# A change to a kernel

A Trainium2 kernel in raw Bass. Each change is traced through the code before it is run; then its result is given, and at the end why.

## The inputs

The reference program's inputs, by name, type and shape:

~~~text
x: float32 [3125, 64]
src: int32 [100000]
dst: int32 [100000]
edge_attr_32: float32 [100000, 32]
L0_gnn_u: float32 [64, 32]
L0_gnn_W1: float32 [160, 32]
L0_gnn_b1: float32 [32]
L0_gnn_W2: float32 [32, 32]
L0_gnn_b2: float32 [32]
L0_gnn_W3: float32 [32, 32]
L0_gnn_b3: float32 [32]
L0_gnn_W4: float32 [160, 32]
L0_gnn_b4: float32 [32]
L0_gnn_W5: float32 [32, 32]
L0_gnn_b5: float32 [32]
L0_gnn_W6: float32 [32, 64]
L0_gnn_b6: float32 [64]
L1_gnn_Wq0: float32 [64, 64]
L1_gnn_bq0: float32 [64]
L1_gnn_Wk0: float32 [64, 64]
L1_gnn_bk0: float32 [64]
L1_gnn_Wv0: float32 [64, 64]
L1_gnn_bv0: float32 [64]
L1_gnn_Ws0: float32 [64, 64]
L1_gnn_bs0: float32 [64]
L1_gnn_ln0_g: float32 [64]
L1_gnn_ln0_b: float32 [64]
L1_gnn_Wq: float32 [3, 64, 64]
L1_gnn_bq: float32 [3, 64]
L1_gnn_Wk: float32 [3, 64, 64]
L1_gnn_bk: float32 [3, 64]
L1_gnn_Wv: float32 [3, 64, 64]
L1_gnn_bv: float32 [3, 64]
L1_gnn_Ws: float32 [3, 64, 64]
L1_gnn_bs: float32 [3, 64]
L1_gnn_ln_g: float32 [3, 64]
L1_gnn_ln_b: float32 [3, 64]
L2_gnn_W1: float32 [4, 4]
L2_gnn_W2: float32 [16, 16]
L2_gnn_epsilons: float32 [4]
L2_gnn_mlp1_w: float32 [16, 128]
L2_gnn_mlp1_b: float32 [16]
L2_gnn_mlp2_w: float32 [6, 16]
L2_gnn_mlp2_b: float32 [6]
L3_gnn_attn_w: float32 [128, 1]
L3_gnn_lin_w: float32 [64, 128]
L3_gnn_lin_b: float32 [64]
~~~

## The kernel

This version passes the check below. Parts that the changes do not touch are left out, as marked.

~~~python
from contextlib import ExitStack, contextmanager
import numpy as np
import concourse.bass as bass
from concourse import mybir
from concourse.alu_op_type import AluOpType as ALU
F32 = mybir.dt.float32
I32 = mybir.dt.int32
U32 = mybir.dt.uint32
BF16 = mybir.dt.bfloat16
ACT = mybir.ActivationFunctionType
AX = mybir.AxisListType
ds = bass.ds
P = 128
N = 3125
# ... lines 15 to 75 left out
def chunked(dram, lo=0, hi=NP):
    return dram[lo:hi, :].rearrange("(c p) f -> p c f", p=P)
# ... lines 78 to 91 left out
def setup_phase(nc, io, dram, keep):
    with phase(nc, "su") as ph:
# ... lines 94 to 120 left out
        away, has = ph.sb("away", [P, NC]), ph.sb("has", [P, NC])
# ... lines 122 to 171 left out
        def _(pool):
# ... lines 173 to 196 left out
            for n, (lo, hi) in enumerate(COLUMNS):
                pool.wait_ge(idx_ready, n + 1)
                for c in range(lo, hi):
# ... lines 200 to 238 left out
        def _(dve):
# ... lines 240 to 264 left out
            for lo, hi in COLUMNS:
                for c in range(lo, hi):
                    s.do(dve.tensor_scalar(hits[:, :], tile_last[:, :], keep["nid"][:, c:c + 1], None, ALU.is_le, ALU.add,
                                           accum_out=bound_tile[:, c:c + 1]))
                s.do(dve.tensor_scalar(bound_tile[:, lo:hi], bound_tile[:, lo:hi], float(T - 1), None, ALU.min))
                dve.tensor_copy(bound_idx[:, lo:hi], bound_tile[:, lo:hi]).then_inc(idx_ready, 1)
# ... lines 271 to 278 left out
            def window_ends(lo, hi):
                for c in range(lo, hi):
# ... lines 281 to 296 left out
            s.do(dve.tensor_scalar(has[:, :], keep["degree"][:, :], 0.0, None, ALU.is_gt))
            s.do(dve.tensor_tensor(bound_tile[:, :], bound_tile[:, :], has[:, :], ALU.mult))
# ... lines 299 to 314 left out
def message_phase(nc, io, dram, keep):
    with phase(nc, "ms") as ph:
# ... lines 317 to 373 left out
        def _(sp):
# ... lines 375 to 398 left out
            with sp.Fori(0, CB // 2):
                for u in range(2):
# ... lines 401 to 412 left out
                    for lo, hi in ((0, 112), (112, ND5 * HI)):
                        sp.dma_start(prefix[lo:hi, ds(first, 4 * PB), :], sums[u][lo:hi, :, :]).then_inc(sums_st[u], 16)
# ... lines 415 to 536 left out
        def _(pe):
# ... lines 538 to 545 left out
            def counts(b, k):
# ... lines 547 to 558 left out
            def body(it, counting, last):
                for u in range(2):
                    b = it * 2 + u
                    if counting:
                        counts(b, 0)
# ... lines 564 to 568 left out
                    if counting:
                        counts(b, 1)
# ... lines 571 to 575 left out
                    if counting:
                        counts(b, 2)
# ... lines 578 to 580 left out
                    if counting:
                        counts(b, 3)
# ... lines 583 to 647 left out
def node_phase(nc, io, dram, keep):
    with phase(nc, "nd") as ph:
# ... lines 650 to 654 left out
        has, inv = ph.sb("has", [P, NC]), ph.sb("inv", [P, NC])
# ... lines 656 to 691 left out
        def _(dve):
# ... lines 693 to 700 left out
            s.do(dve.tensor_scalar(has[:, :], keep["degree"][:, :], 0.0, None, ALU.is_gt))
            s.do(dve.tensor_tensor(inv[:, :], inv[:, :], has[:, :], ALU.mult))
# ... lines 703 to 713 left out
            dve.tensor_tensor(cat[:, :, F + M:P], runs[:, :, M:2 * M], spread(has[:, :], M), ALU.mult).then_inc(joined, 1)
# ... lines 715 to 753 left out
SW = 512
# ... lines 755 to 759 left out
HALVES = [(0, 3 * SW), (3 * SW, N)]
AUG = F + 1
assert NG == 7 and NS == 4
class Softmax:
    def __init__(self, nc, ph, dram, l, ring, buffers, unroll, ahead, counts=False, by_scalar=(0, 2, 4, 6), by_vector=(1, 3, 5), whole=True):
        self.l, self.ring, self.buffers, self.unroll, self.ahead, self.counts = l, ring, buffers, unroll, ahead, counts
# ... lines 766 to 768 left out
        self.logs_d = dram["logs"].rearrange("(c p) s -> c p s", p=P)
        self.logs = [ph.sb(f"logs{k}", [P, NP]) for k in range(buffers)]
# ... lines 771 to 773 left out
        self.sums = ph.sb("sums", [P, NP if whole else ring * P])
        self.fold = ph.sb("fold", [P, F])
        self.parts = ph.sb("parts", [P, 2 * NC])
        if whole:
            self.den = ph.sb("den_all", [P, NC])
        self.peaks = ph.sb("peaks", [P, NS])
        self.neg = [ph.sb(f"neg{u}", [P, 1]) for u in range(unroll)]
        self.pa = ph.ps("pa", [P, 8, SW])
        self.flat = self.pa[:, :, :].rearrange("p b n -> p (b n)")
        self.logs_in = [ph.sem(f"logs_in{k}") for k in range(buffers)]
        if counts:
            self.tiny = ph.sb("tiny", [P, 1])
            self.before = [ph.sb(f"before{u}", [P, NP]) for u in range(2)]
            self.prefix_d = dram["prefix"]
            self.counted, self.logged, self.evened = (ph.sem(n) for n in ("counted", "logged", "evened"))
            self.upto_in = [ph.sem(f"upto_in{k}") for k in range(buffers)]
            self.before_in = [ph.sem(f"before_in{u}") for u in range(2)]
            self.stored = [ph.sem(f"stored{k}") for k in range(buffers)]
        self.ready, self.peaked, self.negated, self.exped, self.turned_es, self.even, self.odd, self.weighed, self.summed = (
            ph.sem(n) for n in ("ready", "peaked", "negated", "exped", "turned_es", "even", "odd", "weighed", "summed"))
        self.folded = ph.sem("folded")
    def loop(self, eng, body):
        if self.counts:
            for c in range(NC):
                body(c, c)
            return
        turns = (NC - self.ahead) // self.unroll
        with eng.Fori(0, turns) as it:
            for i in range(self.unroll):
                body(it * self.unroll + i, i)
        for c in range(turns * self.unroll, NC):
            body(c, c)
    def has(self, c):
        return type(c) is not int or c < NC
    def load(self, sp, meanwhile=lambda: None):
        n = self.buffers
        if self.counts:
            meanwhile()
            for c in range(NC):
                sp.wait_ge(self.evened, c * 2 + 2)
                sp.dma_start(self.logs_d[c], self.logs[c % n][:, 0:N]).then_inc(self.stored[c % n], 16)
            for k in range(n):
                sp.wait_ge(self.stored[k], 16 * len(range(k, NC, n)))
            return
        for k in range(n):
            sp.dma_start(self.logs[k][:, 0:N], self.logs_d[k]).then_inc(self.logs_in[k], 16)
        meanwhile()
        used, done = (sp.alloc_register(f"{name}{self.l}") for name in ("logs_used", "chunks_done"))
        sp.reg_mov(used, 0)
        sp.reg_mov(done, 0)
        def again(k):
            sp.reg_add(used, used, NS)
            sp.reg_add(done, done, 1)
            n_used, n_done = sp.snap(used), sp.snap(done)
            sp.wait_ge(self.ready, 1)
            sp.wait_ge(self.peaked, n_used)
            sp.dma_start(self.logs[k][:, 0:N], self.logs_d[n_done + (n - 1)]).then_inc(self.logs_in[k], 16)
        with sp.Fori(0, (NC - n) // n):
            for k in range(n):
                again(k)
        for c in range((NC - n) // n * n, NC):
            if c + n < NC:
                again(c % n)
    def pool_counts(self, pool, upto, before, after):
        def gather(c):
            k = c % self.buffers
            if c >= self.buffers:
                pool.wait_ge(self.peaked, (c - self.buffers + 1) * NS)
                pool.wait_ge(self.stored[k], 16 * (c // self.buffers))
            pool.indirect_dma_start(self.logs[k][:, :], None, self.prefix_d,
                                    bass.IndirectOffsetOnAxis(upto[:, c:c + 1].bitcast(U32), 0)).then_inc(self.upto_in[k], 16)
            if c >= 2:
                pool.wait_ge(self.counted, c - 1)
            pool.indirect_dma_start(self.before[c % 2][:, :], None, self.prefix_d,
                                    bass.IndirectOffsetOnAxis(before[:, c:c + 1].bitcast(U32), 0)).then_inc(self.before_in[c % 2], 16)
        for c in range(NC):
            gather(c)
            after(c)
    def vector_counts(self, dve, c):
        dve.wait_ge(self.upto_in[c % self.buffers], 16 * (c // self.buffers + 1))
# ... lines 854 to 862 stand in the diff
        dve.wait_ge(self.logged, c * 2 + h + 1)
        part = self.logs[c % self.buffers][:, HALVES[h][0]:HALVES[h][1]]
        dve.scalar_tensor_tensor(part, part, OFF, part, ALU.mult, ALU.min).then_inc(self.evened, 1)
    def turn(self, pe, ident, c, i, g):
        if g in (0, 3):
            pe.wait_ge(self.exped, c * 2 + (2 if g else 1))
        for j, (k, m) in enumerate(GROUPS[g]):
            ins = pe.transpose(self.pa[0:m, 4 + g % 3, P * j:P * j + P], self.xs[i % self.ring][:, P * k:P * k + m], ident)
        ins.then_inc(self.turned_es, 1)
    def apply(self, pe, c, i, w):
        if w == 0:
            pe.wait_ge(self.summed, c + 1)
        if w == NG - 1:
            pe.reg_add(self.evens, self.evens, len(self.by_scalar))
            n = pe.snap(self.evens)
            pe.wait_ge(self.ready, 1)
            pe.wait_ge(self.even, n)
        elif w in self.by_vector:
            pe.wait_ge(self.odd, c * len(self.by_vector) + self.by_vector.index(w) + 1)
        else:
            pe.wait_ge(self.even, c * len(self.by_scalar) + self.by_scalar.index(w) + 1)
        for k, m in GROUPS[w]:
            lo = F * (k % 2)
            ins = pe.matmul(self.pa[lo:lo + F, 7, 0:P], self.v[0:m, k, :], self.esT[0:m, k, :],
                            start=(k < 2), stop=(k >= NC - 2), tile_position=(0, lo))
        if w == NG - 1:
            ins.then_inc(self.weighed, 1)
    def fold_sums(self, pe, weight):
        for c in range(NC):
            if c == NC - 1:
                pe.wait_ge(self.summed, NC + 1)
            ins = pe.matmul(self.flat[:, F * c:F * c + F], self.sums[:, P * c:P * c + P], weight, start=True, stop=True)
        ins.then_inc(self.folded, 1)
    def group(self, g):
        k, m = GROUPS[g][0]
        n = len(GROUPS[g])
        return self.esT[0:m, k:k + n, :].rearrange("p k n -> p (k n)"), self.pa[0:m, 4 + g % 3, 0:P * n]
    def scalar_even(self, act, c, g):
        act.wait_ge(self.turned_es, c * NG + g + 1)
        to, of = self.group(g)
        act.activation(to, of, ACT.Copy).then_inc(self.even, 1)
    def scalar_exp(self, act, c, i, h):
        if h == 0:
            act.wait_ge(self.negated, c + 1)
        part = self.xs[i % self.ring][:, HALVES[h][0]:HALVES[h][1]]
        act.activation(part, part, ACT.Exp, bias=self.neg[i % self.unroll][:, 0:1],
                       accum_out=self.parts[:, ds(c * 2 + h, 1)]).then_inc(self.exped, 1)
    def vector_counters(self, dve):
        self.loads, self.blocks = dve.alloc_register(f"loads{self.l}"), dve.alloc_register(f"blocks{self.l}")
        dve.reg_mov(self.loads, 0)
        dve.reg_mov(self.blocks, 0)
    def tensor_counter(self, pe):
        self.evens = pe.alloc_register(f"evens{self.l}")
        pe.reg_mov(self.evens, 0)
    def vector_peak(self, dve, c, i, b, scores, scored):
        xs, logs = self.xs[i % self.ring], self.logs[i % self.buffers]
        lo, m = PAIRS[b]
        if b == 0:
            dve.wait_ge(self.ready, 1)
            if self.counts:
                dve.wait_ge(self.evened, c * 2 + 2)
            else:
                if i % self.buffers == 0:
                    dve.reg_add(self.loads, self.loads, 16)
                n_in = dve.snap(self.loads)
                dve.wait_ge(self.ready, 1)
                dve.wait_ge(self.logs_in[i % self.buffers], n_in)
        dve.reg_add(self.blocks, self.blocks, 1)
        n = dve.snap(self.blocks)
        dve.wait_ge(self.ready, 1)
        dve.wait_ge(scored, n)
        dve.tensor_tensor_reduce(xs[:, lo:lo + m], scores(b, lo, m), logs[:, lo:lo + m],
                                 1.0, -3e38, ALU.add, ALU.max, self.peaks[:, b:b + 1]).then_inc(self.peaked, 1)
    def vector_neg(self, dve, c, i):
        neg = self.neg[i % self.unroll]
        dve.wait_ge(self.peaked, (c + 1) * NS)
        dve.tensor_reduce(neg[:, :], self.peaks[:, :], AX.X, ALU.max).then_inc(self.dv, 1)
        dve.wait_ge(self.dv, c + 1)
        dve.tensor_scalar(neg[:, :], neg[:, :], -1e29, -1.0, ALU.max, ALU.mult).then_inc(self.negated, 1)
    def vector_odd(self, dve, c, g):
        dve.wait_ge(self.turned_es, c * NG + g + 1)
        to, of = self.group(g)
        dve.tensor_copy(to, of).then_inc(self.odd, 1)
    def vector_out(self, dve, c, i):
        dve.wait_ge(self.weighed, c + 1)
        dve.tensor_copy(self.sums[:, ds(c * P, P)], self.pa[:, 7, 0:P]).then_inc(self.summed, 1)
    def scalar_out(self, act, c):
        act.wait_ge(self.weighed, c + 1)
        act.activation(self.sums[:, ds(c * P, P)], self.pa[:, 7, 0:P], ACT.Copy).then_inc(self.summed, 1)
    def scalar_sums(self, act, c, i):
        lo = P * (i % self.ring)
        act.wait_ge(self.weighed, c + 1)
        act.activation(self.sums[:, lo:lo + P], self.pa[:, 7, 0:P], ACT.Copy).then_inc(self.summed, 1)
    def vector_fold(self, dve, ident):
        dve.tensor_tensor(self.fold[:, :], ident[:, 0:F], ident[:, F:P], ALU.add)
    def vector_mean(self, dve, s, out):
        dve.wait_ge(self.exped, 2 * NC)
        s.do(dve.tensor_reduce(self.den[:, :], self.parts[:, :].rearrange("p (c h) -> p c h", h=2), AX.X, ALU.add))
        s.do(dve.tensor_scalar(self.den[:, :], self.den[:, :], 1e-30, None, ALU.max))
        s.do(dve.reciprocal(self.den[:, :], self.den[:, :]))
        dve.wait_ge(self.folded, 1)
        s.mark(dve.tensor_tensor(out, self.flat[:, 0:NC * F].rearrange("p (c f) -> p c f", f=F), spread(self.den[:, :]), ALU.mult))
def conv_weights(ctx, nc, k):
    def sb(name, shape):
        return ctx.enter_context(nc.sbuf_tensor(f"conv{k}_{name}", shape, F32))
    return {"q": sb("wq", [AUG, 2 * F]), "k": sb("wk", [AUG, F]), "vs": sb("wvs", [AUG, 2 * F]),
            "gain": sb("gain", [P, F]), "offset": sb("offset", [P, F])}
CONV_LOADS = 12
def load_conv_weights(sp, io, w, l, weighted):
    if l == 0:
        W = {k: io[f"L1_gnn_W{k}0"] for k in "qkvs"}
        B = {k: io[f"L1_gnn_b{k}0"] for k in "qkvs"}
        g_d, b_d = io["L1_gnn_ln0_g"], io["L1_gnn_ln0_b"]
    else:
        W = {k: io[f"L1_gnn_W{k}"][l - 1] for k in "qkvs"}
        B = {k: io[f"L1_gnn_b{k}"][l - 1, :] for k in "qkvs"}
        g_d, b_d = io["L1_gnn_ln_g"][l - 1, :], io["L1_gnn_ln_b"][l - 1, :]
    for to, columns in ((w["k"], "k"), (w["q"], "qq"), (w["vs"], "vs")):
        for n, of in enumerate(columns):
            sp.dma_start(to[0:F, F * n:F * n + F], W[of]).then_inc(weighted, 16)
            sp.dma_start(to[F:AUG, F * n:F * n + F], row(B[of])).then_inc(weighted, 16)
    sp.dma_start(w["gain"][:, :], row(g_d).to_broadcast([P, F])).then_inc(weighted, 16)
    sp.dma_start(w["offset"][:, :], row(b_d).to_broadcast([P, F])).then_inc(weighted, 16)
def conv_phase(nc, io, dram, keep, l):
    with phase(nc, f"c{l}") as ph:
        weights = keep["conv"][l % 2]
        kT, qT = ph.sb("kT", [P, NP]), ph.sb("qT", [P, NP])
        q_st = [ph.sb(f"q_st{u}", [P, P]) for u in range(3)]
        res = ph.sb("res", [P, NC, F])
        sm = Softmax(nc, ph, dram, l, ring=3, buffers=3, unroll=3, ahead=2, counts=(l == 0), whole=False)
        joined, scaled = ph.sb("joined", [P, 3, F]), ph.sb("scaled", [P, F])
        den, stats, moments = ph.sb("den", [P, 1]), ph.sb("stats", [P, 6]), ph.sb("moments", [P, 3, 2])
        variance, last_variance, power = (ph.sb(n, [P, 1]) for n in ("variance", "last_variance", "power"))
        rstd = [ph.sb(f"rstd{u}", [P, 1]) for u in range(3)]
        last_stats, last_moments, last_rstd = ph.sb("last_stats", [P, 6]), ph.sb("last_moments", [P, 2]), ph.sb("last_rstd", [P, 1])
        sm.dv = ph.sem("peak_steps")
        v, pa, flat = sm.v, sm.pa, sm.flat
        hT = sm.esT[:, :, :].rearrange("p k n -> p (k n)")
        (blank, weighted, turned, flipped_even, flipped_odd, q_made, k_made, vs_made, q_out, k_even, k_odd, vs_out, staged, scored,
         dv, spread_known, guarded, rooted, halved, read_back, last_known, last_rooted, finished) = (ph.sem(n) for n in (
             "blank", "weighted", "turned", "flipped_even", "flipped_odd", "q_made", "k_made", "vs_made", "q_out", "k_even", "k_odd",
             "vs_out", "staged", "scored", "dv", "spread_known", "guarded", "rooted", "halved", "read_back", "last_known",
             "last_rooted", "finished"))
        block = ph.block()
        h = keep["x"] if l == 0 else keep["h"]
# ... lines 1008 to 1065 left out
        def _(pe):
# ... lines 1067 to 1145 left out
                if type(c) is int and c + 3 >= NC:
                    pe.wait_ge(sm.peaked, NC * NS)
                pe.matmul(pa[:, 3, 0:F], sm.sums[:, P * (i % 3):P * (i % 3) + P], sm.fold[:, :], start=True, stop=True).then_inc(sm.folded, 1)
            def body(c, i, earlier):
                def look(b):
                    if sm.has(c + 2):
                        scores(c + 2, i + 2, b)
                def turn(g):
                    sm.turn(pe, keep["ident"][:, :], c, i, g)
                def apply(g):
                    sm.apply(pe, c, i, g)
                turn(0)
                turn(1)
                turn(2)
                look(0)
                if i:
                    pe.wait_ge(read_back, c)
                look(1)
                apply(0)
                apply(1)
                turn(3)
                turn(4)
                apply(2)
                turn(5)
                apply(3)
                turn(6)
                look(2)
                look(3)
                if i:
                    fold(earlier(1), i - 1)
                apply(4)
                apply(5)
                apply(6)
            loop(pe, body)
            pe.wait_ge(sm.summed, NC + 1)
            fold(NC - 1, NC - 1)
        @block.vector
        def _(dve):
            if l == 0:
                dve.memset(sm.tiny[:, :], 1e-18)
            sm.vector_fold(dve, keep["ident"])
            dve.sem_inc(sm.ready, 1)
            for g in (1, 3, 5):
                lo, m = BANKS[g]
                dve.wait_ge(turned, g + 1)
                dve.tensor_copy(hT[0:F, lo:lo + m], pa[0:F, g, 0:m]).then_inc(flipped_odd, 1)
            for g in (1, 3, 5):
                lo, m = BANKS[g]
                dve.wait_ge(k_made, g + 1)
                dve.tensor_copy(kT[F:P, lo:lo + m], pa[F:P, g, 0:m]).then_inc(k_odd, 1)
            sm.vector_counters(dve)
            if l == 0:
                for c in range(3):
                    sm.vector_counts(dve, c)
                for c in range(2):
                    for hf in range(2):
                        sm.vector_logs(dve, c, hf)
            def of_pair(b, lo, m):
                return flat[:, 2 * SW * (b % 2):2 * SW * (b % 2) + m]
            def values(g):
                k, n = GROUPS[g][0][0], len(GROUPS[g])
                vs = pa[:, VS_BANK[g], 0:P * n].rearrange("p (c f) -> p c f", f=P)
                dve.wait_ge(vs_made, g + 1)
                dve.tensor_copy(v[:, k:k + n, :], vs[:, :, 0:F])
                if l:
                    dve.tensor_tensor(res[:, k:k + n, :], vs[:, :, F:P], h[:, k:k + n, :], ALU.add).then_inc(vs_out, 1)
                else:
                    dve.tensor_copy(res[:, k:k + n, :], vs[:, :, F:P]).then_inc(vs_out, 1)
            for b in range(NS):
                sm.vector_peak(dve, 0, 0, b, of_pair, scored)
            sm.vector_neg(dve, 0, 0)
            sm.vector_peak(dve, 1, 1, 0, of_pair, scored)
            sm.vector_peak(dve, 1, 1, 1, of_pair, scored)
            values(0)
            values(1)
            sm.vector_peak(dve, 1, 1, 2, of_pair, scored)
            values(2)
            values(3)
            sm.vector_peak(dve, 1, 1, 3, of_pair, scored)
            sm.vector_neg(dve, 1, 1)
# ... lines 1226 to 1232 stand in the diff
            PER = JOIN + FINISH + SETTLE
            def stage_steps(c, part):
                if type(c) is int and c < 0:
                    return Steps(dve, dv, 0)
                return Steps(dve, dv, c * PER + (JOIN, JOIN + FINISH, PER + JOIN - SETTLE, JOIN + FINISH)[part])
            def chunk(t, c):
                return t[:, ds(c, 1), :].rearrange("p o f -> p (o f)")
            def join(c, i, s):
                a, m = joined[:, i % 3, :], moments[:, i % 3, :]
                dve.wait_ge(sm.ready, 1)
                dve.wait_ge(sm.exped, c * 2 + 2)
                s.do(dve.tensor_scalar(den[:, :], sm.parts[:, ds(c * 2, 1)], sm.parts[:, ds(c * 2 + 1, 1)], 1e-30, ALU.add, ALU.max))
                s.do(dve.reciprocal(den[:, :], den[:, :]))
                dve.wait_ge(sm.folded, c + 1)
                s.do(dve.scalar_tensor_tensor(a, pa[:, 3, 0:F], den[:, 0:1], chunk(res, c), ALU.mult, ALU.add))
                dve.sem_inc(read_back, 1)
                s.do(dve.bn_stats(stats[:, :], a))
                dve.sem_inc(halved, 1)
                dve.bn_aggr(m, stats[:, :]).then_inc(spread_known, 1)
            def finish(c, i, s):
                a, m = joined[:, i % 3, :], moments[:, i % 3, :]
                dve.wait_ge(spread_known, c + 1)
                s.do(dve.scalar_tensor_tensor(a, a, m[:, 0:1], weights["gain"][:, :], ALU.subtract, ALU.mult))
                dve.wait_ge(rooted, c + 1)
                s.do(dve.scalar_tensor_tensor(a, a, rstd[i % 3][:, 0:1], weights["offset"][:, :], ALU.mult, ALU.add))
                if l < 3:
                    s.mark(dve.tensor_scalar(chunk(keep["h"], c), a, 0.0, None, ALU.max))
                    return
                s.do(dve.scalar_tensor_tensor(scaled[:, :], a, 0.0, chunk(keep["x"], c), ALU.max, ALU.add))
                s.do(dve.bn_stats(last_stats[:, :], scaled[:, :]))
                dve.sem_inc(halved, 1)
                dve.bn_aggr(last_moments[:, :], last_stats[:, :]).then_inc(last_known, 1)
            def settle(c, s):
                dve.wait_ge(last_rooted, c + 1)
                dve.wait_ge(last_known, c + 1)
                s.mark(dve.tensor_scalar(chunk(keep["x"], c), scaled[:, :], last_moments[:, 0:1], last_rstd[:, 0:1], ALU.subtract, ALU.mult))
            def body(c, i, earlier):
                def peak(b):
# ... lines 1271 to 1283 stand in the diff
                peak(2)
# ... lines 1285 to 1297 stand in the diff
            if l == 3:
                settle(NC - 2, stage_steps(NC - 2, 2))
            finish(NC - 1, NC - 1, stage_steps(NC - 1, 0))
            if l == 3:
                settle(NC - 1, stage_steps(NC - 1, 3))
        @block.scalar
        def _(act):
            for g in (0, 2, 4, 6):
                lo, m = BANKS[g]
                act.wait_ge(turned, g + 1)
                act.activation(hT[0:F, lo:lo + m], pa[0:F, g, 0:m], ACT.Copy).then_inc(flipped_even, 1)
            def q_rows(g):
                lo, m = BANKS[g]
                act.wait_ge(q_made, g + 1)
                act.activation(qT[:, lo:lo + m], pa[:, Q_BANK[g], 0:m], ACT.Copy, scale=float(F) ** -0.5).then_inc(q_out, 1)
            def stage(c, i):
                act.activation(q_st[i % 3][:, :], qT[:, ds(c * P, P)], ACT.Copy).then_inc(staged, 1)
            q_rows(0)
            act.wait_ge(q_out, 1)
            stage(0, 0)
            for g in (0, 2, 4, 6):
                lo, m = BANKS[g]
                act.wait_ge(k_made, g + 1)
                act.activation(kT[0:F, lo:lo + m], pa[0:F, g, 0:m], ACT.Copy).then_inc(k_even, 1)
            stage(1, 1)
            stage(2, 2)
            if l == 0:
                for c in range(3):
                    sm.scalar_logs(act, c)
            for g in range(1, NG):
                q_rows(g)
            act.wait_ge(q_out, NG)
            for hf in range(2):
# ... lines 1331 to 1338 stand in the diff
                    stage(c + 3, i + 3)
                if sm.has(c + 1):
                    sm.scalar_exp(act, c + 1, i + 1, 0)
                sm.scalar_even(act, c, 4)
                sm.scalar_even(act, c, 6)
# ... lines 1344 to 1349 stand in the diff
WS = 2 * H16 + F
SB = 8
TB = 4 * SB
HB = QT // SB
SBLK = SB * P
RING = 3
TURN = 2 * RING
assert HB % TURN == 1 and HB > TURN
assert NC <= TB and HB % 2 == 1 and HB * SB == QT and 2 * H16 == M
TAB_LOADS = 10
AHEAD = 2
def table_weights(ctx, nc):
    def sb(name, shape):
        return ctx.enter_context(nc.sbuf_tensor(f"tab_{name}", shape, F32))
    return {"w1": sb("w1", [F, D4]), "w2": sb("w2", [F, H16]), "mix": sb("mix", [F, 2 * H16 + F])}
def load_table_weights(sp, io, w, weighted):
    for d in range(D4):
        lo = H16 * d
        sp.dma_start(w["w1"][lo:lo + H16, :], io["L2_gnn_W1"][:, d:d + 1].rearrange("a b -> b a").to_broadcast([H16, D4]), allow_slow_non_contiguous=True).then_inc(weighted, 16)
        sp.dma_start(w["w2"][lo:lo + H16, :], io["L2_gnn_W2"].rearrange("a b -> b a"), allow_slow_non_contiguous=True).then_inc(weighted, 16)
    sp.dma_start(w["mix"][:, 0:H16], io["mlp1_T"][0:F, :]).then_inc(weighted, 16)
    sp.dma_start(w["mix"][:, H16:2 * H16], io["mlp1_T"][F:2 * F, :]).then_inc(weighted, 16)
class SheafFirst:
    def __init__(self, ph):
        self.got_s = ph.sb("got_s1", [P, TB, WS])
        self.st_src = ph.sb("st_src1", [P, SB, 4], I32)
        self.got, self.staged = ph.sem("got1"), ph.sem("staged1")
    def stage(self, dve, keep):
        dve.tensor_copy(self.st_src[:, :, :].rearrange("p i k -> p k i"),
                        keep["src"][:, :].rearrange("p (k t) -> p k t", k=4)[:, :, 0:SB]).then_inc(self.staged, 1)
    def gather(self, pool, dram, lo, hi):
        pool.wait_ge(self.staged, 1)
        for i in range(lo, hi):
            for k in range(4):
                pool.indirect_dma_start(
                    self.got_s[:, 4 * i + k, :], None, dram["sheaf_src"],
                    bass.IndirectOffsetOnAxis(self.st_src[:, i, k:k + 1].bitcast(U32), 0)).then_inc(self.got, 16)
def sheaf_tables_phase(nc, io, dram, keep):
    with phase(nc, "st") as ph:
        xT = ph.sb("xT", [F, NP])
        same, of_block = ph.sb("same", [F, H16]), ph.sb("of_block", [F, D4])
        w1x, w2x = ph.sb("w1x", [F, D4, H16]), ph.sb("w2x", [F, D4, H16])
        both, full = ph.sb("both", [F, 2 * H16 + F]), ph.sb("full", [F, 2 * H16 + F])
        root = ph.sb("root", [P, NC])
        heads = ph.sb("heads", [P, M])
        pt = ph.ps("pt", [P, 8, SW])
        turned, even, odd, made, halved, tabled, rooted, dv, built, combined, stored, spread_in, heads_in = (ph.sem(n) for n in (
            "turned", "even", "odd", "made", "halved", "tabled", "rooted", "dv", "built", "combined", "stored", "spread", "heads_in"))
        block = ph.block()
        src_tab, dst_tab, first, weights = keep["src_tab"], keep["dst_tab"], keep["first_block"], keep["tab"]
        SPLIT = 4
        WIDE = 2 * H16 + F
        @block.sync
        def _(sp):
            lo = 4 * SPLIT
            sp.wait_ge(tabled, SPLIT)
            sp.dma_start(chunked(dram["table_dst"], 0, P * lo), dst_tab[:, 0:lo, :]).then_inc(stored, 16)
            sp.dma_start(chunked(dram["sheaf_src"], 0, P * lo), src_tab[:, 0:lo, :]).then_inc(stored, 16)
            sp.wait_ge(tabled, NG)
            sp.dma_start(chunked(dram["table_dst"], P * lo), dst_tab[:, lo:NC, :]).then_inc(stored, 16)
            sp.dma_start(chunked(dram["sheaf_src"], P * lo), src_tab[:, lo:NC, :]).then_inc(stored, 16)
            sp.wait_ge(stored, 64)
        @block.gpsimd
        def _(pool):
            def scatter(c):
                pool.indirect_dma_start(dram["spread"], bass.IndirectOffsetOnAxis(keep["first_idx"][:, c:c + 1].bitcast(U32), 0),
                                        dst_tab[:, c, :], None).then_inc(spread_in, 16)
            for g in range(NG):
                if g == NG - 2:
                    pool.wait_ge(stored, 64)
                    pool.indirect_dma_start(heads[:, :], None, dram["table_dst"],
                                            bass.IndirectOffsetOnAxis(keep["head_idx"][:, 0:1].bitcast(U32), 0)).then_inc(heads_in, 16)
                pool.wait_ge(tabled, g + 1)
                for c, _m in GROUPS[g]:
                    scatter(c)
            first.gather(pool, dram, 0, AHEAD)
            pool.wait_ge(spread_in, 16 * NC)
            pool.wait_ge(heads_in, 16)
            pool.dma_start(dram["spread"][0:EP, :].rearrange("(q e) f -> q e f", q=4)[:, 0, :], heads[0:4, :]).then_inc(spread_in, 16)
            first.gather(pool, dram, AHEAD, 2 * AHEAD)
# ... lines 1430 to 1866 left out
def sheaf_node_phase(nc, io, dram, keep):
    with phase(nc, "sn") as ph:
        agg = ph.sb("agg", [P, NC, F])
        edge_rows = ph.sb("edge_rows", [P, 3, F])
        across, has = ph.sb("across", [P, 3, NC]), ph.sb("has", [P, NC])
# ... lines 1872 to 1892 left out
        def _(dve):
# ... lines 1894 to 1897 left out
            s.do(dve.tensor_scalar(has[:, :], keep["degree"][:, :], 0.0, None, ALU.is_gt))
# ... lines 1899 to 1905 left out
            s.do(dve.tensor_tensor(rest[:, :, :], rest[:, :, :], spread(has[:, :]), ALU.mult))
            s.do(dve.tensor_tensor(rest[:, :, :], rest[:, :, :], keep["loops"][:, :, :], ALU.add))
            s.mark(dve.tensor_tensor(rest[:, :, :], rest[:, :, :], spread(keep["dis"][:, :]), ALU.mult))
            s.mark(dve.tensor_tensor(has[:, :], has[:, :], keep["dis"][:, :], ALU.mult))
# ... lines 1910 to 1917 left out
            def gathered(g):
# ... lines 1919 to 1921 left out
                s.do(dve.tensor_tensor(sums, sums, each(has, k, n), ALU.mult))
# ... lines 1923 to 1966 left out
def attention_phase(nc, io, dram, keep, out):
    with phase(nc, "at") as ph:
# ... lines 1969 to 1979 left out
        sm = Softmax(nc, ph, dram, "a", ring=4, buffers=2, unroll=4, ahead=3, by_scalar=tuple(range(NG)), by_vector=())
        sm.dv = ph.sem("peak_steps")
# ... lines 1982 to 2039 left out
        def _(dve):
# ... lines 2041 to 2074 left out
            def body(c, i):
                if not sm.has(c + 2):
# ... lines 2077 to 2094 left out
        def _(act):
# ... lines 2096 to 2114 left out
            def body(c, i):
                for g in (0, 1, 2):
                    sm.scalar_even(act, c, g)
                if sm.has(c + 1):
# ... lines 2119 to 2121 left out
                if sm.has(c + 1):
# ... lines 2123 to 2126 left out
def program(nc, io, out):
    def scratch(name, shape, dt=F32):
        return nc.dram_tensor(name, shape, dt, kind="Internal").ap()
    dram = {
# ... lines 2131 to 2133 left out
        "logs": scratch("logs", (NP, N)),
# ... lines 2135 to 2208 left out
~~~

## The check

Each version is built for the chip and then run in the instruction-level simulator with its race detector on. The run must end, and the outputs must be finite and agree with the reference within bounds. A version can fail by a data race, a semaphore race, a deadlock, NaN or inf, wrong values, a read of memory that it has not written, or a refusal by the build. The simulator fills memory that was never written with NaN and refuses most reads of bytes that still belong to an earlier tile.

## Change 1, to the kernel above

~~~diff
--- before.py
+++ after.py
@@ -854,9 +854,9 @@
         dve.wait_ge(self.before_in[c % 2], 16 * (c // 2 + 1))
         logs = self.logs[c % self.buffers]
         dve.tensor_tensor(logs[:, 0:N], logs[:, 0:N], self.before[c % 2][:, 0:N], ALU.subtract).then_inc(self.counted, 1)
-    def scalar_logs(self, act, c):
+    def scalar_logs(self, act, c, halves=(0, 1)):
         act.wait_ge(self.counted, c + 1)
-        for lo, hi in HALVES:
+        for lo, hi in (HALVES[h] for h in halves):
             part = self.logs[c % self.buffers][:, lo:hi]
             act.activation(part, part, ACT.Ln, bias=self.tiny[:, 0:1], scale=float(np.e)).then_inc(self.logged, 1)
     def vector_logs(self, dve, c, h):
@@ -1226,7 +1226,6 @@
             for g in (4, 5, 6):
                 values(g)
             if l == 0:
-                sm.vector_counts(dve, 3)
                 for hf in range(2):
                     sm.vector_logs(dve, 2, hf)
             JOIN, FINISH, SETTLE = 4, 4 if l == 3 else 3, 1 if l == 3 else 0
@@ -1271,13 +1270,16 @@
                     if sm.has(c + 2):
                         sm.vector_peak(dve, c + 2, i + 2, b, of_pair, scored)
                 def logs(hf):
-                    if l == 0 and sm.has(c + 3):
-                        sm.vector_logs(dve, c + 3, hf)
+                    if l == 0 and c > 0 and sm.has(c + 2):
+                        sm.vector_logs(dve, c + 2, hf)
+                logs(0)
                 sm.vector_odd(dve, c, 1)
                 peak(0)
+                logs(1)
                 sm.vector_odd(dve, c, 3)
                 peak(1)
-                logs(0)
+                if l == 0 and sm.has(c + 3):
+                    sm.vector_counts(dve, c + 3)
                 sm.vector_odd(dve, c, 5)
                 if i > 1:
                     finish(earlier(2), i - 2, stage_steps(earlier(2), 0))
@@ -1285,13 +1287,10 @@
                 peak(3)
                 if sm.has(c + 2):
                     sm.vector_neg(dve, c + 2, i + 2)
-                logs(1)
                 if i:
                     join(earlier(1), i - 1, stage_steps(earlier(2), 1))
                 if l == 3 and i > 1:
                     settle(earlier(2), stage_steps(earlier(2), 2))
-                if l == 0 and sm.has(c + 4):
-                    sm.vector_counts(dve, c + 4)
             loop(dve, body)
             finish(NC - 2, NC - 2, stage_steps(NC - 2, 0))
             join(NC - 1, NC - 1, stage_steps(NC - 2, 1))
@@ -1331,8 +1330,8 @@
                 sm.scalar_exp(act, 0, 0, hf)
             def body(c, i, earlier):
                 sm.scalar_even(act, c, 0)
-                if l == 0 and sm.has(c + 3):
-                    sm.scalar_logs(act, c + 3)
+                if l == 0 and c > 0 and sm.has(c + 2):
+                    sm.scalar_logs(act, c + 2, (1,))
                 sm.scalar_even(act, c, 2)
                 if sm.has(c + 3):
                     act.wait_ge(scored, (c + 1) * NS)
@@ -1344,6 +1343,8 @@
                 if sm.has(c + 1):
                     sm.scalar_exp(act, c + 1, i + 1, 1)
                 sm.scalar_sums(act, c, i)
+                if l == 0 and sm.has(c + 3):
+                    sm.scalar_logs(act, c + 3, (0,))
             loop(act, body)
 D4 = 4
 H16 = F // D4
~~~

### Trace

1. The hunks, in order.
 - `scalar_logs` gains `halves=(0, 1)`. It touches `self.logs[c % 3]`, the wait on `counted` and the increments of `logged`.
 - The vector prologue loses `sm.vector_counts(dve, 3)` (`counted`, `logs[0]`, `before[1]`).
 - In the vector body, `logs(hf)` serves chunk c+2 for c > 0, where it served c+3. `logs(0)` moves to the head of the body and `logs(1)` goes between `peak(0)` and `vector_odd(3)`. `vector_counts(c + 3)` goes after `peak(1)`. These touch `logged`, `evened` and `counted`.
 - The old `logs(1)` after `vector_neg` and the old `vector_counts(c + 4)` go.
 - The scalar body does half 1 of chunk c+2 after `scalar_even(0)`, for c > 0.
 - The scalar body ends with half 0 of chunk c+3.

2. Sizes. N = 3125 and P = 128 give NC = 25 chunks. The code asserts `NG == 7 and NS == 4`. Layer 0 is built with `counts=(l == 0)`, `buffers=3` and `ahead=2`. All the changed body lines act only for l == 0. The local `loop` in `conv_phase` is left out, but `Softmax.loop` with counts calls `body(c, c)` for every chunk, and the guards `sm.has(c + 3)` fit c = 0 to 24 in order.

3. Does `logged` still count in the order that its waiter assumes? `vector_logs` waits `dve.wait_ge(self.logged, c * 2 + h + 1)`.
 - The scalar prologue does chunks 0, 1 and 2 whole: logged 6.
 - Scalar body 0 skips the half-1 line and ends with half 0 of chunk 3: logged 7.
 - Body 1 does half 1 of chunk 3 (8), then half 0 of chunk 4 (9).
 - Body 10 does half 1 of chunk 12 (26) and half 0 of chunk 13 (27).
 - Body 21 ends with half 0 of chunk 24 (49). Body 22 does half 1 of chunk 24 (50).
 The formula gives 49 and 50 for chunk 24, so the numbering closes.

4. Does `counted` still match? The vector prologue makes counted 3. Body 0 now does chunk 3 (counted 4), and body 21 does chunk 24 (counted 25). `scalar_logs` for chunk 3 waits `counted >= 4` at the end of scalar body 0. Each chunk is counted exactly once, since the removed prologue call for chunk 3 is replaced by body 0. This closes.

5. Can `vector_counts(3)` in body 0 be reached and met? It waits on `upto_in[0] >= 32` and `before_in[1] >= 32`. The gather of chunk 3 into `logs[0]` waits for `peaked >= 4` (chunk 0 peaked in the prologue) and `stored[0] >= 16`. The store waits for `evened >= 2`, which the two halves of chunk 0 provide in the prologue. The `before[1]` gather waits for `counted >= 2`. All come from earlier vector work or from the DMA queues. The placing of the gather calls is in left-out lines, but nothing printed makes them depend on vector body 0. The buffer's former contents were read and stored before it is overwritten.

6. Does `evened` keep its order and count? The only printed increment is in `vector_logs`, `.then_inc(self.evened, 1)`, one per half.
 - Prologue: chunks 0 and 1 give 4, then chunk 2 with both halves gives 6.
 - Body 0: `c > 0` is false, so nothing is added and the count stays 6.
 - Body 1: `logs(0)` is half 0 of chunk 3 and brings 7. `logs(1)` is half 1 of chunk 3 and would bring 8.
 As a sequence the numbers are right. Where each stands relative to its waiters is the next question.

7. Who waits on `evened` inside the vector body? `peak(0)` calls `sm.vector_peak(dve, c + 2, i + 2, 0, ...)`, and its b == 0 branch has, under `if self.counts:`, the line `dve.wait_ge(self.evened, c * 2 + 2)`. The c there is the chunk being peaked.
 - Body 0 peaks chunk 2 and needs `evened >= 6`. The prologue has given 6, so it passes.
 - Body 1 peaks chunk 3 and needs `evened >= 8`.
 The new order in body 1 is `logs(0)`, `vector_odd(1, 1)`, `peak(0)`, `logs(1)`. At `peak(0)`, seven increments have been issued. The eighth is carried by `logs(1)`, which is the next call on the same engine's instruction stream.

8. Could another engine or a reordering supply the eighth? The Scalar engine raises `logged`, never `evened`. The sync queue only waits on it (`sp.wait_ge(self.evened, c * 2 + 2)`). The Trainium skill states that the VectorE queue is strict FIFO and gives each engine one instruction stream with its own program counter, so the wait in `peak(0)` cannot be passed by the later `scalar_tensor_tensor` of `logs(1)`. In raw code nothing moves it ahead either. The wait at 8 is unmeetable while the producer stands behind it.

9. Is the old order different in this respect? Before, chunk c+3 was evened in body c and peaked in body c+1: chunk 3 was finished in body 0, giving 8 before body 1's `peak(0)`. The change moved the second half into the very body that peaks the chunk, yet left the b == 0 wait at the whole-chunk count. No hunk touches `vector_peak`, so the wait is not relaxed to 7 for the first column pair.

10. Is body 1 reached at all, and does anything fail before? Body 1's `logs(0)` waits for `logged >= 7`. That needs scalar body 0 to finish: `scalar_sums` waits for `weighed >= 1`, which PE's `apply(6)` in body 0 gives after `summed`, `odd` and `even` waits served by body 0 of the other engines. PE's `look` calls in body 0 score chunk 2, which vector body 0 peaks with `evened` at 6. If any of these stalled, the outcome would again be a hang.

11. Does a race come earlier, in body 0? The in-place Ln of chunk 3, half 0, starts after `counted >= 4`. The evening of that half waits for `logged >= 7`. In body 1 the Scalar engine's half 1 and the Vector engine's half 0 touch disjoint columns, split at `3 * SW`. Those accesses are ordered or disjoint.

12. What follows the stall: `peaked` never gets chunk 3's first increment, so the gather of chunk 6 and the tensor engine's later scores stop. The store of chunk 3 also waits for `evened >= 8`. Nothing on these chains raises `evened`.

13. Weighing. The counts of `logged` and `counted` and the buffer hand-offs hold. One fault is certain on every schedule: in layer 0, vector body 1, `peak(0)` waits for `evened >= 8` while only 7 can have arrived and the eighth comes from `logs(1)` behind it. No race or bad value is met before it. The forecast is a deadlock.

Verdict before the run: it deadlocks (chance of passing: 2 in 100).

### Result

The version deadlocked.

~~~text
DeadlockException: Deadlock detected!
simulate(): machine quiescent with 54 timeline(s) still parked — deadlock:
  core 0 I-22371: parked on SemWait { wait: SyncWait { sync_type: semaphore, id: 105, ant_name: Some("c0_evened"), wait_mode: sem_ge_imm, wait_value: Some(8), wait_reg: None }, receive_overhead_ns: 11 }
  core 0 I-2752: parked on SemWait { wait: SyncWait { sync_type: semaphore, id: 105, ant_name: Some("c0_evened"), wait_mode: sem_ge_imm, wait_value: Some(8), wait_reg: None }, receive_overhead_ns: 0 }
  core 0 I-2852: parked on SemWait { wait: SyncWait { sync_type: semaphore, id: 115, ant_name: Some("c0_peaked"), wait_mode: sem_ge_imm, wait_value: Some(16), wait_reg: None }, receive_overhead_ns: 8 }
  core 0 I-3372: parked on SemWait { wait: SyncWait { sync_type: semaphore, id: 120, ant_name: Some("c0_odd"), wait_mode: sem_ge_imm, wait_value: Some(5), wait_reg: None }, receive_overhead_ns: 29 }
[cut]
~~~

## Trying a fix

Step 7 found it: both waits on `c0_evened` for 8 concern chunk 3, the Vector engine's in `peak(0)` and the sync queue's store; `c0_peaked` 16 and `c0_odd` 5 follow. The repair waits for half 0 at pair 0 and half 1 at pair 1, keeping the new placement.

~~~diff
--- before.py
+++ after.py
@@ -921,5 +921,5 @@
             dve.wait_ge(self.ready, 1)
             if self.counts:
-                dve.wait_ge(self.evened, c * 2 + 2)
+                dve.wait_ge(self.evened, c * 2 + 1)
             else:
                 if i % self.buffers == 0:
@@ -928,4 +928,6 @@
                 dve.wait_ge(self.ready, 1)
                 dve.wait_ge(self.logs_in[i % self.buffers], n_in)
+        if self.counts and b == 1:
+            dve.wait_ge(self.evened, c * 2 + 2)
         dve.reg_add(self.blocks, self.blocks, 1)
         n = dve.snap(self.blocks)
~~~

In body 1 `peak(0)` now needs 7, which `logs(0)` gives, and `peak(1)` needs 8, which `logs(1)` gives before it. The risk is that `PAIRS` is left out: pair 0 likely covers columns 0 to 1024, inside half 0, which ends at 1536. If it were wider, a race would show. Later pairs follow the full wait, the store still waits for both halves, and no further cycle appears in the printed order. Chance of passing: 88 in 100.

The patched version passed the check.

The run confirms that splitting the wait clears the deadlock and that no other check failed; the version was not run on a chip. The patch cures the fault: `logs(1)` keeps its place after `peak(0)`, and nothing is given up. The width of pair 0 was guessed, since `PAIRS` is left out. "If it were wider, a race would show" is false up to column 1536, where half 0 ends.

## Why change 1 failed

An in-order engine cannot pass a wait whose missing increment comes from an instruction later in its own stream. The rule comes from the code plus the Trainium skill: "Trainium Architecture — The Big Picture" gives each engine its own instruction stream, and "TensorE: Matmul & The Clock Gate" calls the VectorE queue strict FIFO. Before the change, each chunk that the body evened was finished one body ahead of its first peak, so the whole-chunk wait was safe.

A chip would hang too (not run).

The trace in hindsight. The forecast was right, and steps 6 to 8 decided it. One claim in step 10 is false: PE's `apply(6)` comes after "`summed`, `odd` and `even` waits served by body 0 of the other engines". For `summed` this cannot be: `apply(0)` of body 0 needs `summed` at 1, while `scalar_sums` of body 0 waits for `weighed` at 1, which comes after it. The final wait for NC + 1 = 26 against 25 chunk increments points to one earlier increment, likely in lines left out. Steps 2 and 5 leaned on left-out lines (the local `loop`, the placing of the gathers). The tensor engine's wait for `odd` at 5 lies in `apply(3)` of body 1, past the wait for 4 that the Vector engine's body 1 serves, so body 1 was reached, which settles the doubt in step 10. The patched version's pass agrees with the counts of `logged` and `counted` in steps 3 and 4.

To carry over. When a producer is moved relative to a wait on the same in-order engine, recount the increments that can arrive before that wait. If the rest can come only from later in the same stream, move the producer ahead of the wait. Where the consumer at first reads only a finished part, the wait can instead be lowered to the count that covers that part, with the full wait before the first read of the rest.
